# A change to a kernel

A Trainium2 kernel in raw Bass. Each change is traced through the code before it is run; then its result is given, and at the end why.

## The inputs

From the reference program:

~~~python
kernel_name = 'mk_lm_tower_d1_tok_ids256_r4_b7be50'
~~~

The reference program's inputs, by name, type and shape:

~~~text
x: int32 [2, 2048]
L0_tok_ple_table: float32 [32000, 512]
L0_attn_ln_g: float32 [64]
L0_attn_ln_b: float32 [64]
L0_attn_in_w: float32 [256, 64]
L0_attn_conv_w: float32 [128, 4]
L0_attn_conv_b: float32 [128]
L0_attn_out_w: float32 [64, 256]
L0_attn_f_in_w: float32 [256, 128]
L0_attn_f_conv_w: float32 [128, 4]
L0_attn_f_conv_b: float32 [128]
L0_attn_f_xproj_w: float32 [40, 128]
L0_attn_f_dt_w: float32 [128, 8]
L0_attn_f_dt_b: float32 [128]
L0_attn_f_Alog: float32 [128, 16]
L0_attn_f_D: float32 [128]
L0_attn_f_out_w: float32 [128, 128]
L0_attn_b_in_w: float32 [256, 128]
L0_attn_b_conv_w: float32 [128, 4]
L0_attn_b_conv_b: float32 [128]
L0_attn_b_xproj_w: float32 [40, 128]
L0_attn_b_dt_w: float32 [128, 8]
L0_attn_b_dt_b: float32 [128]
L0_attn_b_Alog: float32 [128, 16]
L0_attn_b_D: float32 [128]
L0_attn_b_out_w: float32 [128, 128]
L0_ffn_router_w: float32 [32, 64]
L0_ffn_router_b: float32 [32]
L0_ffn_W1: float32 [32, 64, 16]
L0_ffn_b1: float32 [32, 16]
L0_ffn_W2: float32 [32, 16, 64]
L0_ffn_b2: float32 [32, 64]
~~~

## The kernel

This version passes the check below. Parts that the changes do not touch are left out, as marked.

~~~python
from contextlib import ExitStack
import numpy as np
import concourse.bass as bass
from concourse import mybir
from concourse.alu_op_type import AluOpType as ALU
ACT = mybir.ActivationFunctionType
F32 = mybir.dt.float32
BF16 = mybir.dt.bfloat16
I32 = mybir.dt.int32
AX = mybir.AxisListType.X
P = 128
T = 512
NQ = 4
NR = 4
BIG = float(2.0 ** 120)
EPS = 1e-5
class Chain:
    def __init__(self, eng, sem):
        self.eng, self.sem, self.k = eng, sem, 0
    def mark(self, ins):
        ins.then_inc(self.sem, 1)
        self.k += 1
    def wait(self):
        self.eng.wait_ge(self.sem, self.k)
    def step(self, ins):
        self.mark(ins)
        self.wait()
def build(nc, ins, out):
    x, table = ins["x"], ins["L0_tok_ple_table"]
    B, L = x.shape
    V, HID = table.shape
    DM = ins["L0_attn_ln_g"].shape[0]
    DH = ins["L0_attn_conv_w"].shape[0]
    NS = ins["L0_attn_f_Alog"].shape[1]
    R = ins["L0_attn_f_dt_w"].shape[1]
    E, _, H = ins["L0_ffn_W1"].shape
    SLICE = 3
    NTOK = B * L
    TILES = NTOK // P
    TB = TILES // B
    TC = T // P
    NCH = NTOK // T
    CB = L // T
    NBLK = E * H // P
    UNITS = 2 * NCH
    PADW = L + 6
    DIRS = ("f", "b")
    assert DH == P and NQ * 32 == DH and NR * 4 == NS and 2 * DM == P and B == 2
    def batch(u):
        return u // (2 * CB)
    def way(u):
        return (u % (2 * CB)) // CB
    def chunk(u):
        k = u % (2 * CB)
        return k if k < CB else 2 * CB - 1 - k
    def tile0(u):
        return TB * batch(u) + TC * chunk(u)
    def starts(u):
        return u % CB == 0
    def carries(u):
        return 0 <= u < UNITS and u % CB != CB - 1
    def is_unit(u):
        return 0 <= u < UNITS
    def nth(u):
        return CB * batch(u) + u % CB
    ENDS = {5: 4, 7: 5, 9: 6, 11: 7}
    QUICK = (12, 13, 14)
    LASTS = (4, 5, 6, 7, 12, 13, 14, 15)
    BEGINS = (5, 7, 9, 11, 13, 14, 15, 16)
    def on_dve(u):
        if u == 0:
            return (0, 1, 3)
        return (1, 2, 3) if u in () else (1, 3)
    def on_pool(u):
        return tuple(r for r in range(NR) if r not in on_dve(u))
# ... lines 76 to 86 left out
    def norm_a(u):
        if 1 <= u <= CB:
            return CB + u - 1
        return NCH + nth(ENDS[u]) if u in ENDS else None
    def norm_b(u):
        return norm_a(u - 1)
    with ExitStack() as ctx:
        def sb(name, shape, dt=F32):
            return ctx.enter_context(nc.sbuf_tensor(name, shape, dt))
        sems = {}
        def sem(name):
            if name not in sems:
                sems[name] = ctx.enter_context(nc.semaphore(name))
            return sems[name]
        def wait(eng, name, value):
            if value > 0:
                eng.wait_ge(sem(name), value)
        ps = ctx.enter_context(nc.psum_tensor("ps", [P, 8, T], F32))
        bc_dram = nc.dram_tensor("bc_dram", (UNITS, 2 * NS, T), F32, kind="Internal").ap()
        dt_dram = nc.dram_tensor("dt_dram", (UNITS, P, T), F32, kind="Internal").ap()
        du_dram = nc.dram_tensor("du_dram", (UNITS, P, T), F32, kind="Internal").ap()
# ... lines 108 to 115 left out
        XR = DM + E + 1
# ... lines 117 to 149 left out
        du = sb("du", [P, T])
# ... lines 151 to 166 left out
        def carve(at, *shape, rows=P):
            n = int(np.prod(shape))
            v = staging[0:rows, at:at + n]
            if len(shape) > 1:
                names = "abcd"[:len(shape)]
                v = v.rearrange(f"p ({' '.join(names)}) -> p {' '.join(names)}",
                                **{k: s for k, s in zip(names, shape)})
            return v, at + n
# ... lines 175 to 193 left out
        def flat(ap):
            return ap.rearrange("p a b -> p (a b)")
        def conv_wT(d, k):
            return wT[:, 2 + 4 * d + k, :]
        Y, SHORT, PRE, ZED, LONG = 3, 4, 5, 6, 7
        BANKS = {12: (PRE, LONG, PRE, LONG), 13: (PRE, LONG, PRE, LONG), 14: (PRE, 0, 1, 2), 15: (0, 1, 2, Y)}
        BC_BANKS = {0: 2, 1: LONG, 2: LONG, 3: LONG}
        def b_bank(u, r):
            return Y if (u, r) == (0, 1) else SHORT
        def out_bank(u):
            return SHORT if u == UNITS - 1 else PRE if u in BANKS else LONG
        lg_ps = ps[:, ZED, 256:256 + TC * E].rearrange("p (t e) -> p t e", e=E)
        eq_ps = ps[:, ZED, 384:384 + TC * E].rearrange("p (t e) -> p t e", e=E)
        def stat(n, at, width):
            return ps[:, ZED, 384 + 32 * (n % 2) + at:384 + 32 * (n % 2) + at + width]
        def lnr(n, k, width):
            return lnrs[:, n % 2, k, 0:width]
        def x_of(u):
            return xr[:, u % 4, :]
        def z_of(u):
            return zr[:, u % 4, :]
        def act_at(u, shift):
            at = chunk(u) * T + shift
            return act[:, batch(u), at:at + T]
        def zeds(u):
            return {1: (1, 2), 2: (3, 4), 3: (5, 6)}.get(u, (u + 3,) if u + 3 < UNITS else ())
        def decay_bank(u, r, q):
            return ps[:, (NQ * NR * u + NQ * r + q) % 3, :]
        def scan_nth(u, r, q):
            return NQ * NR * u + NQ * r + q + 1
        def loaded(u):
            return 64 * ((u + 1) // 2)
        def B_loaded(u):
            return 16 * sum(len(on_pool(v)) for v in range(u + 1) if v % 2 == u % 2)
        def xfT_of(u):
            return xfT[:, nth(u) % 2, :]
        def x0_of(tile):
            return x0[:, tile:tile + TC, :]
        A = lambda n: ins["L0_attn_" + n]
        F = lambda n: ins["L0_ffn_" + n]
# ... lines 234 to 264 left out
        FIRST, REST, LATE = 16 * len(first_loads), 16 * len(rest_loads), 16 * len(late_loads)
        WAY = tuple(16 * len(ld) for ld in way_loads)
        block = ctx.enter_context(nc.Block())
        @block.sync
        def _(sp):
# ... lines 270 to 278 left out
            def store_bc(u):
                sp.wait_ge(sem("bc_in_sbuf"), u + 1)
                sp.dma_start(bc_dram[u], bc_sb[:]).then_inc(sem("bc_in_dram"), 16)
            def store_dt(u):
                sp.wait_ge(sem("dt_ready"), u + 1)
                sp.dma_start(dt_dram[u], dt[:]).then_inc(sem("dt_in_dram"), 16)
            def store_du(u):
                sp.wait_ge(sem("du_ready"), u + 1)
                sp.dma_start(du_dram[u], du[:]).then_inc(sem("du_in_dram"), 16)
            def spread(dst, rows):
                return sp.dma_start(dst, rows.unsqueeze(1).broadcast_to([32, 4, T]))
            def first_quarter(q):
                rows = slice(32 * q, 32 * q + 32)
                sp.wait_ge(sem("dt_ready"), 1)
                spread(dtS[:, 0, q, :], dt[rows]).then_inc(sem(f"dt_first_{q}"), 16)
                sp.wait_ge(sem("du_ready"), 1)
                spread(duS[:, 0, q, :], du[rows]).then_inc(sem(f"du_first_{q}"), 16)
            def load_dt(u):
                wait(sp, "decay_ready", NQ * NR * (u - 1))
                sp.wait_ge(sem("dt_in_dram"), 16 * u)
                for q in range(NQ):
                    spread(dtS[:, u % 2, q, :], dt_dram[u][32 * q:32 * q + 32]).then_inc(sem(f"dtS_in_{u % 2}"), 16)
            def load_du(u):
                if u >= 2:
                    sp.wait_ge(sem("dbu_dve"), dve_nth[u - 2, NR - 1])
                if u >= 2:
                    sp.wait_ge(sem("dbu_pool"), pool_nth[u - 2, on_pool(u - 2)[-1]])
                sp.wait_ge(sem("du_in_dram"), 16 * u)
                for q in range(NQ):
                    spread(duS[:, u % 2, q, :], du_dram[u][32 * q:32 * q + 32]).then_inc(sem(f"duS_in_{u % 2}"), 16)
            def four_rows(u, of, r):
                at = NS * of + 4 * r
                return bc_dram[u][at:at + 4].unsqueeze(0).broadcast_to([32, 4, T])
            def load_B(u):
                if u >= 2:
                    sp.wait_ge(sem("dbu_pool"), pool_nth[u - 2, on_pool(u - 2)[-1]])
                sp.wait_ge(sem("bc_in_dram"), 16 * (u + 1))
                for n, r in enumerate(on_pool(u)):
                    sp.dma_start(repB[:, u % 2, n, :], four_rows(u, 0, r)).then_inc(sem(f"repB_in_{u % 2}"), 16)
            def load_C(u):
                wait(sp, "hc_ready", NR * (u - 1))
                sp.wait_ge(sem("bc_in_dram"), 16 * (u + 1))
                for r in range(NR):
                    sp.dma_start(repC[:, u % 2, r, :], four_rows(u, 1, r)).then_inc(sem(f"repC_in_{u % 2}"), 16)
            def store_out(u):
                m = nth(u)
                to = out.rearrange("b (t p) d -> p (b t) d", p=P)[:, tile0(u):tile0(u) + TC, :]
                sp.wait_ge(sem("fin_ready"), m + 1)
                sp.dma_start(to, fin[:]).then_inc(sem("out_done"), 16)
# ... lines 328 to 362 left out
        def _(pool):
            ch = Chain(pool, sem("pool_step"))
            def fill_where(view, pattern, base, fill):
                ch.step(pool.affine_select(out=view, in_=view, compare_op=ALU.not_equal, fill=fill,
                                           base=base, pattern=pattern, channel_multiplier=1))
            ch.step(pool.memset(ident[:], 0.0))
            pool.affine_select(out=ident[:], in_=ident[:], compare_op=ALU.not_equal, fill=1.0, base=0,
                               pattern=[[-1, P]], channel_multiplier=1).then_inc(sem("ident_ready"), 1)
            rows = table.rearrange("v (s d) -> (v s) d", d=DM)
            def gather(t):
                pool.indirect_dma_start(
                    out=x0[:, t, :], out_offset=None, in_=rows,
                    in_offset=bass.IndirectOffsetOnAxis(ap=idx[:, t:t + 1], axis=0),
                ).then_inc(sem(f"gathered_{t // TC}"), 16)
            pool.wait_ge(sem("idx_ready"), 1)
            for t in range(2 * TC):
                gather(t)
            def dt_times_x(u):
                pool.wait_ge(sem("dt_ready"), u + 1)
                if u == 1:
                    for q in range(NQ):
                        pool.wait_ge(sem(f"du_first_{q}"), 16)
                else:
                    pool.wait_ge(sem("du_in_dram"), 16 * (u - 1))
                pool.wait_ge(sem("x_ready"), u + 1)
                pool.tensor_tensor(du[:], dt[:], x_of(u), ALU.mult).then_inc(sem("du_ready"), 1)
            def input_product(u, r):
                if u:
                    pool.wait_ge(sem(f"duS_in_{u % 2}"), loaded(u))
                else:
                    for q in range(NQ):
                        pool.wait_ge(sem(f"du_first_{q}"), 16)
                pool.wait_ge(sem(f"repB_in_{u % 2}"), B_loaded(u))
                wait(pool, "folded", NR * (u - 1) + r + 1)
                row = repB[:, u % 2, on_pool(u).index(r), :].unsqueeze(1).broadcast_to([P, NQ, T])
                pool.tensor_tensor(st[:, r], duS[:, u % 2], row, ALU.mult).then_inc(sem("dbu_pool"), 1)
            def by_c(u, r):
                if r == 0:
                    pool.wait_ge(sem(f"repC_in_{u % 2}"), 64 * (u // 2 + 1))
                pool.wait_ge(sem("scanned"), scan_nth(u, r, NQ - 1))
                if carries(u):
                    pool.wait_ge(sem("carried"), carry_nth[u, r])
                row = repC[:, u % 2, r, :].unsqueeze(1).broadcast_to([P, NQ, T])
                pool.tensor_tensor(st[:, r], st[:, r], row, ALU.mult).then_inc(sem("hc_ready"), 1)
            ch.step(pool.memset(maskf, 0.0))
            fill_where(maskf.rearrange("p n (e h) -> p n e h", h=H),
                       [[-(P // H), NBLK], [-1, P // H], [0, H]], 0, -BIG)
            pool.iota(ranki[:], pattern=[[-1, E]], base=E, channel_multiplier=0).then_inc(sem("consts"), 1)
            for t in range(2 * TC, TILES):
                gather(t)
            for u in range(UNITS):
                if u:
                    by_c(u - 1, NR - 1)
                if u == 0:
                    dt_times_x(1)
                if 2 in on_pool(u):
                    input_product(u, 2)
                if u == 1:
                    dt_times_x(2)
                by_c(u, 0)
                by_c(u, 1)
                if u + 1 < UNITS:
                    input_product(u + 1, 0)
                by_c(u, 2)
                if 0 < u < UNITS - 2:
                    dt_times_x(u + 2)
            u = UNITS - 1
            for q in range(NQ - 1):
                pool.wait_ge(sem("scanned"), scan_nth(u, NR - 1, q))
                pool.tensor_tensor(st[:, NR - 1, q], st[:, NR - 1, q], repC[:, u % 2, NR - 1, :], ALU.mult) \
                    .then_inc(sem("hc_ready"), 1)
        @block.tensor
        def _(pe):
            pe.wait_ge(sem("ident_ready"), 1)
            pe.wait_ge(sem("ids_clamped"), 1)
            pe.transpose(ps[:, 7, 0:TILES], idx_f, ident[0:TILES, 0:TILES]).then_inc(sem("idx_ps"), 1)
            def turn(bank, at, src):
                k, m = src.shape[0], src.shape[1]
                return pe.transpose(ps[0:m, bank, at:at + k], src, ident[0:k, 0:k])
            def write_nought(n, bank):
                for _ in range(n):
                    pe.matmul(ps[:, bank, :], nought[:], nought[:].unsqueeze(1).broadcast_to([P, TC, P]),
                              start=True, stop=True)
# ... lines 446 to 461 left out
            def way_b_weights():
                pe.wait_ge(sem("taps_ready"), 9)
                for k in range(4):
                    mm = turn(3, P * k, dir_taps[:, 1, k])
                mm.then_inc(sem("wT_ps"), 1)
                for d in range(2):
                    turn(4, P * d, dir_ow[:, d])
                    turn(4, 2 * P + DM * d, out_w[:, P * d:P * d + P])
                turn(4, 3 * P, dir_w[:, 1, 1]).then_inc(sem("wT_ps"), 1)
                pe.wait_ge(sem("wT_copied"), 7)
                turn(2, 0, xbc[:, 1])
                turn(2, P, dt_w[:, 1]).then_inc(sem("wT_ps"), 1)
            def dt_weights(d, copies):
                pe.wait_ge(sem("wT_copied"), copies)
                pe.matmul(ps[:, 2 if d else PRE, 2 * P:3 * P], xdt[:, d], dt_wT[:, d], start=True, stop=True) \
                  .then_inc(sem("dtproj_ps"), 1)
            def turn_chunk(n):
                pe.wait_ge(sem("u2_ready"), n + 1)
                wait(pe, "uT_ready", 2 * n)
                if n >= CB:
                    pe.wait_ge(sem("gate_ready"), n if n > CB else CB - 1)
                if n == 2:
                    pe.wait_ge(sem("bc_in_sbuf"), 2)
                for t in range(TC):
                    mm = pe.transpose(ps[:, LONG, t * P:t * P + P], flat(u2d[:, t]), ident[:])
                mm.then_inc(sem("turned"), 1)
# ... lines 488 to 503 left out
            def gate_chunk(n, bank):
                if n == 0:
                    pe.wait_ge(sem("uT_ready"), 2)
                    pe.wait_ge(sem("wT_copied"), 7)
                elif n == 1:
                    pe.wait_ge(sem("bc_in_sbuf"), 4)
                else:
                    pe.wait_ge(sem("act_ready"), CB + 1 if n == CB - 1 else n + 1)
                    pe.wait_ge(sem("gate_ready"), n)
                c = n % CB
                pe.matmul(ps[:, bank, :], gate_wT[:], uT[0:DM, c * T + 3:c * T + 3 + T],
                          start=True, stop=True).then_inc(sem("gate_ps"), 1)
            def conv(u, bank):
                pe.wait_ge(sem("act_ready"), CB * batch(u) + (CB if way(u) else chunk(u) + 1))
                if bank == PRE:
                    pe.wait_ge(sem("dt_ready"), u)
                elif u == 1:
                    pe.wait_ge(sem("x_ready"), 1)
                elif u == 3:
                    pe.wait_ge(sem("act_ready"), 3)
                for k in range(4):
                    mm = pe.matmul(ps[:, bank, :], conv_wT(way(u), k), act_at(u, 6 - k if way(u) else k),
                                   start=(k == 0), stop=(k == 3))
                mm.then_inc(sem("conv_ps"), 1)
            def zed(u, bank, at):
                wait(pe, "z_ready", u)
                if u == 0:
                    pe.wait_ge(sem("act_ready"), 4)
                    pe.wait_ge(sem("wT_late"), 1)
                if bank == ZED:
                    if norm_b(at) is not None and norm_b(at) < NCH:
                        pe.wait_ge(sem("u_added"), norm_b(at) + 1)
                    if at - 1 in ENDS:
                        pe.wait_ge(sem("choice_ready"), nth(ENDS[at - 1]) + 1)
                pe.matmul(ps[:, bank, :], wT[:, 10 + way(u), :], act_at(u, 3), start=True, stop=True) \
                  .then_inc(sem("z_ps"), 1)
            def pre(u):
                pe.wait_ge(sem("x_ready"), u + 1)
                wait(pe, "dt_ready", u)
                pe.wait_ge(sem("dtproj_ready"), min(u, 1) + 1)
                pe.matmul(ps[:, PRE, :], dtproj[:, way(u), :], x_of(u), start=True, stop=True) \
                  .then_inc(sem("pre_ps"), 1)
            def sum_dt(u):
                pe.wait_ge(sem("sp_c"), u + 1)
                pe.matmul(ps[:, PRE, :], ident[:], l_[:], start=True, stop=False)
                pe.matmul(ps[:, PRE, :], minus[:], e_[:], start=False, stop=False)
                pe.matmul(ps[:, PRE, :], ident[:], v_[:], start=False, stop=True).then_inc(sem("dt_ps"), 1)
            def bc(u):
                pe.wait_ge(sem("x_ready"), u + 1)
                if u > 3:
                    pe.wait_ge(sem("dbu_dve"), dve_nth[u - 2, 1])
                elif u == 3:
                    pe.wait_ge(sem("bc_in_sbuf"), 3)
                elif u == 2:
                    pe.wait_ge(sem("x_ready"), 4)
                elif u:
                    pe.wait_ge(sem("uT_ready"), 4)
                else:
                    pe.wait_ge(sem("wT_copied"), 9)
                pe.matmul(ps[0:2 * NS, BC_BANKS.get(u, SHORT), :], wT[:, 15, 2 * NS * way(u):2 * NS * way(u) + 2 * NS], x_of(u),
                          start=True, stop=True).then_inc(sem("bc_ps"), 1)
            def b_rows(u, r):
                if r == 0:
                    pe.wait_ge(sem("wT_late"), 1)
                    pe.wait_ge(sem("rows_ready"), 1)
                elif r == 1 and u == 0:
                    pe.wait_ge(sem("wT_late"), 1)
                elif r == 1:
                    pe.wait_ge(sem("dbu_dve"), dve_nth[u - 1, NR - 1])
                elif r == 2:
                    pe.wait_ge(sem("gated"), u)
                elif u:
                    pe.wait_ge(sem("x0_added"), u)
                else:
                    pe.wait_ge(sem("dbu_dve"), dve_nth[u, 0])
                pe.matmul(ps[:, b_bank(u, r), :], Bw[:, way(u), r, :], x_of(u), start=True, stop=True) \
                  .then_inc(sem("b_ps"), 1)
            def skip_product(u):
                if u:
                    pe.wait_ge(sem("yz_ready"), u)
                else:
                    pe.wait_ge(sem("dbu_dve"), dve_nth[0, 1])
                    pe.wait_ge(sem("skips_ready"), 2)
                pe.matmul(ps[:, Y, :], skip[:, way(u), :], x_of(u), start=True, stop=False, skip_group_check=True)
            def add_nought(n, start=False):
                for _ in range(n):
                    pe.matmul(ps[:, Y, :], nought[:], flat(Bw[:, 0]),
                              start=start, stop=False, skip_group_check=True)
            def sum_states(u, r):
                pe.wait_ge(sem("hc_ready"), NR * u + r + 1)
                for q in range(NQ):
                    mm = pe.matmul(ps[32 * q:32 * q + 32, Y, :], fold[:], st[:, r, q],
                                   start=False, stop=(r == NR - 1), skip_group_check=True)
                mm.then_inc(sem("folded"), 1)
            def way_out(u):
                pe.wait_ge(sem("yz_ready"), u + 1)
                if u and u + 3 < UNITS:
                    pe.wait_ge(sem("bc_in_sbuf"), u + 4)
                elif u + 1 < UNITS:
                    pe.wait_ge(sem("dbu_dve"), dve_nth[u + 1, 1])
                else:
                    pe.wait_ge(sem("dbu_dve"), dve_nth[u, NR - 1])
                pe.matmul(ps[:, SHORT, :], wT[:, 12 + way(u), :], z_of(u), start=True, stop=True) \
                  .then_inc(sem("way_out"), 1)
            def partial(u):
                pe.wait_ge(sem("gated"), u + 1)
                if is_unit(u + 1) and 2 in on_dve(u + 1):
                    pe.wait_ge(sem("dbu_dve"), dve_nth[u + 1, 2])
                if u + 1 < UNITS:
# ... lines 613 to 622 left out
            def turn_normed(u):
                pe.wait_ge(sem("xf_ready"), nth(u) + 1)
                for h in range(TC // 2):
                    mm = pe.transpose(ps[:, ZED, h * P:h * P + P], flat(xf[:, 2 * h:2 * h + 2]), ident[:])
                mm.then_inc(sem("xfT_ps"), 1)
            def logits(u):
                pe.wait_ge(sem("xfT_ready"), 2 * nth(u) + 2)
                if nth(u) == 0:
                    pe.wait_ge(sem("late_in"), LATE)
                for t in range(TC):
                    mm = pe.matmul(lg_ps[:, t], xfT_of(u)[:, t * P:t * P + P], router_wT[:], start=True, stop=True)
                mm.then_inc(sem("logits_ps"), 1)
            def turn_choice(u):
                pe.wait_ge(sem("choice_ready"), nth(u) + 1)
                if u in BANKS:
                    pe.wait_ge(sem("hidden"), NBLK * nth(u))
                elif nth(u):
                    pe.wait_ge(sem("fin_ready"), nth(u))
                else:
                    pe.wait_ge(sem("gate_ready"), NCH)
                for t in range(TC):
                    mm = pe.transpose(ps[0:E, LONG, t * P:t * P + P], oh[:, t], ident[:])
                mm.then_inc(sem("choice_ps"), 1)
            def free_bank(u, k):
                m = nth(u)
                if u < UNITS - 2:
                    if k == 0 and u == QUICK[0]:
                        pe.wait_ge(sem("dt_ready"), UNITS)
                    elif k == 0:
                        pe.wait_ge(sem("fin_ready"), m)
                    elif k == 1 and u == QUICK[0]:
                        pe.wait_ge(sem("fin_ready"), m)
                        pe.wait_ge(sem("choiceT"), 2 * m + 2)
                    elif k == 1:
                        pe.wait_ge(sem("choiceT"), 2 * m + 2)
                    else:
                        pe.wait_ge(sem("hidden"), NBLK * m + k - 1)
                elif u < UNITS - 1:
                    if k == 0:
                        pe.wait_ge(sem("fin_ready"), m)
                    else:
                        pe.wait_ge(sem("scanned"), scan_nth(UNITS - 1, NR - 1, NQ - 1))
                elif k < 3:
                    pe.wait_ge(sem("hidden"), NBLK * m - 3 + k)
                else:
                    pe.wait_ge(sem("yz_ready"), UNITS)
            def hidden(u, k):
                m = nth(u)
                bank = BANKS[u][k] if u in BANKS else LONG
                if u in BANKS:
                    pe.wait_ge(sem("choiceT"), 2 * m + 1)
                    free_bank(u, k)
                elif k == 0:
                    pe.wait_ge(sem("choiceT"), 2 * m + 2)
                else:
                    pe.wait_ge(sem("hidden"), NBLK * m + k)
                pe.matmul(ps[:, bank, :], w1[:, k, :], xfT_of(u), start=True, stop=True) \
                  .then_inc(sem("hidden_ps"), 1)
# ... lines 681 to 697 left out
            def turn_back(u):
                pe.wait_ge(sem("moe_relu"), nth(u) + 1)
                for g in range(TC // 2):
                    mm = pe.transpose(ps[:, out_bank(u), T // 2 + g * P:T // 2 + g * P + P], moeT[:, g * P:g * P + P],
                                      ident[:])
                mm.then_inc(sem("moe_turned"), 1)
# ... lines 704 to 729 left out
            skip_product(0)
            conv(2, PRE)
            zed(0, ZED, 0)
            conv(3, LONG)
# ... lines 734 to 740 left out
            for u in range(1, UNITS):
                second, third = u - 1 in ENDS, u - 2 in ENDS
                if u > 1 and u + 2 < UNITS:
                    pre(u + 2)
                if u - 2 in QUICK:
# ... lines 746 to 856 left out
        def _(sc):
            def exp_ln_tables():
                sc.preload_act_table_set("natural_log_exp_and_others")
            def silu_tables():
                sc.preload_act_table_set("silu_and_others")
# ... lines 862 to 867 left out
            def decay_rates(d):
                sc.wait_ge(sem("alog_ready"), d + 1)
                sc.activation(negA[:, d], negA[:, d], ACT.Exp).then_inc(sem("expA"), 1)
            def out_of_psum(dst, src, name="wT_copied"):
                sc.activation(dst, src, ACT.Copy).then_inc(sem(name), 1)
            def first_abs():
                sc.wait_ge(sem("sp_a"), 1)
                sc.activation(e_[:], ps[:, PRE, :], ACT.Abs, bias=dt_b[:, 0:1]).then_inc(sem("sp_a"), 1)
            def first_plus1():
                sc.wait_ge(sem("sp_e"), 1)
                sc.activation(ga[:], e_[:], ACT.Identity, bias=1.0).then_inc(sem("sp_w"), 1)
            def first_ln():
                sc.wait_ge(sem("sp_w"), 1)
                sc.activation(l_[:], ga[:], ACT.Ln).then_inc(sem("sp_l"), 1)
            def squares(n):
                sc.wait_ge(sem("centred"), n + 1)
                sc.activation(sq[:], xc[:, n % 2], ACT.Square).then_inc(sem("squared"), 1)
            def rsqrt(n):
                w = 2 * TC if n < NCH else TC
                sc.wait_ge(sem("ln_var"), n + 1)
                sc.activation(lnr(n, 0, w), stat(n, 8, w), ACT.Ln).then_inc(sem("ln_log"), 1)
                sc.wait_ge(sem("ln_log"), n + 1)
                sc.activation(lnr(n, 1, w), lnr(n, 0, w), ACT.Exp, scale=-0.5).then_inc(sem("ln_rsqrt"), 1)
            def uT_chunk(n):
                sc.wait_ge(sem("turned"), n + 1)
                if n >= CB:
                    sc.wait_ge(sem("gate_ps"), n - CB + 1)
                at = (n % CB) * T
                for h in range(2):
                    rows = slice(DM * h, DM * h + DM)
                    sc.activation(uT[rows, at + 3 + h:at + 3 + h + T], ps[rows, LONG, :], ACT.Identity,
                                  scale=ln_g[rows, 0:1], bias=ln_b[rows, 0:1]).then_inc(sem("uT_ready"), 1)
            def act_silu(n, bank):
                sc.wait_ge(sem("x_ps"), n + 1)
                at = 3 + (n % CB) * T
                sc.activation(act[:, n // CB, at:at + T], ps[:, bank, :], ACT.Silu, bias=conv_b[:, 0:1]) \
                  .then_inc(sem("act_ready"), 1)
            def gate_silu(n, bank):
                sc.wait_ge(sem("gate_ps"), n + 1)
                sc.activation(gate[:, n * T:n * T + T], ps[:, bank, :], ACT.Silu).then_inc(sem("gate_ready"), 1)
            def conv_silu(u, bank):
                if u >= 4:
                    sc.wait_ge(sem("folded"), NR * (u - 4) + 1)
                    sc.wait_ge(sem("dbu_dve"), dve_nth[u - 4, NR - 1])
                sc.wait_ge(sem("conv_ps"), u + 1)
                sc.activation(x_of(u), ps[:, bank, :], ACT.Silu, bias=conv_b[:, 1 + way(u):2 + way(u)]) \
                  .then_inc(sem("x_ready"), 1)
            def z_silu(u, bank):
                if u >= 4:
                    sc.wait_ge(sem("way_out"), u - 3)
                sc.wait_ge(sem("z_ps"), u + 1)
                sc.activation(z_of(u), ps[:, bank, :], ACT.Silu).then_inc(sem("z_ready"), 1)
            def softplus_in(u):
                d = way(u)
                sc.wait_ge(sem("pre_ps"), u + 1)
                wait(sc, "dt_ready", u)
                sc.activation(v_[:], ps[:, PRE, :], ACT.Relu, bias=dt_b[:, d:d + 1]).then_inc(sem("sp_a"), 1)
                sc.activation(e_[:], ps[:, PRE, :], ACT.Abs, bias=dt_b[:, d:d + 1]).then_inc(sem("sp_a"), 1)
            def softplus_exp(u):
                sc.wait_ge(sem("sp_a"), 2 * u + 2)
                sc.activation(e_[:], e_[:], ACT.Exp, scale=-1.0).then_inc(sem("sp_e"), 1)
            def softplus_plus1(u):
                sc.wait_ge(sem("sp_e"), u + 1)
                sc.activation(ps[:, PRE, :], e_[:], ACT.Identity, bias=1.0).then_inc(sem("sp_w"), 1)
            def softplus_ln(u):
                sc.wait_ge(sem("sp_w"), u + 1)
                sc.activation(l_[:], ps[:, PRE, :], ACT.Ln).then_inc(sem("sp_l"), 1)
            def dt_out(u):
                sc.wait_ge(sem("dt_ps"), u)
                if u == 1:
                    for q in range(NQ):
                        sc.wait_ge(sem(f"dt_first_{q}"), 16)
                else:
                    sc.wait_ge(sem("dt_in_dram"), 16 * (u - 1))
                sc.wait_ge(sem("du_ready"), u)
                sc.activation(dt[:], ps[:, PRE, :], ACT.Copy).then_inc(sem("dt_ready"), 1)
            def bc_out(u):
                sc.wait_ge(sem("bc_ps"), u + 1)
                wait(sc, "bc_in_dram", 16 * u)
                sc.activation(bc_sb[:], ps[0:2 * NS, BC_BANKS.get(u, SHORT), :], ACT.Copy).then_inc(sem("bc_in_sbuf"), 1)
            def decay(u, r, q):
                if u == 0 and r == 0:
                    sc.wait_ge(sem(f"dt_first_{q}"), 16)
                elif r == 0 and q == 0:
                    sc.wait_ge(sem(f"dtS_in_{u % 2}"), loaded(u))
                wait(sc, "scanned", scan_nth(u, r, q) - 3)
                sc.activation(decay_bank(u, r, q), dtS[:, u % 2, q], ACT.Exp,
                              scale=negA[:, way(u), q, r:r + 1]).then_inc(sem("decay_ready"), 1)
            def keep_last(u, r):
                if carries(u):
                    sc.wait_ge(sem("scanned"), scan_nth(u, r, NQ - 1))
                    sc.activation(carry[:, r, :], st[:, r, :, 0 if way(u) else T - 1], ACT.Copy) \
                      .then_inc(sem("carried"), 1)
            def new_x(u):
                sc.wait_ge(sem("attn_ps"), u + 1)
                sc.activation(x0_of(tile0(u)), ps[:, SHORT, 0:TC * DM].rearrange("p (t d) -> p t d", d=DM), ACT.Copy) \
                  .then_inc(sem("x0_added"), 1)
            def normed_out(u):
                sc.wait_ge(sem("xfT_ps"), nth(u) + 1)
                for h in range(2):
                    sc.activation(
                        xfT_of(u)[0:DM, :].rearrange("p (g h t) -> p g h t", h=2, t=P)[:, :, h],
                        ps[DM * h:DM * h + DM, ZED, 0:T // 2].rearrange("p (g t) -> p g t", t=P),
                        ACT.Copy).then_inc(sem("xfT_ready"), 1)
            def choice_mask(u):
                sc.wait_ge(sem("choice_ps"), nth(u) + 1)
                sc.activation(xfT_of(u)[DM:DM + E, :], ps[0:E, LONG, :], ACT.Identity, scale=-1.0, bias=1.0) \
                  .then_inc(sem("choiceT"), 1)
            def choice_rows(u):
                wait(sc, "moe_ps", nth(u))
                sc.activation(ohT[:], ps[0:E, LONG, :], ACT.Copy).then_inc(sem("choiceT"), 1)
            def choice_out(u):
                choice_mask(u)
                choice_rows(u)
            def hidden_relu(u, k):
                sc.wait_ge(sem("hidden_ps"), NBLK * nth(u) + k + 1)
                if u == UNITS - 1:
                    sc.wait_ge(sem("moe_ps"), nth(u))
                sc.activation(hid[:, k, :], ps[:, BANKS[u][k] if u in BANKS else LONG, :], ACT.Relu,
                              bias=b1[:, k:k + 1]).then_inc(sem("hidden"), 1)
            def moe_relu(u):
                sc.wait_ge(sem("moe_ps"), nth(u) + 1)
                sc.activation(moeT[:], ps[:, out_bank(u), 0:T // 2], ACT.Relu).then_inc(sem("moe_relu"), 1)
            def burst(u):
                if 2 <= u <= CB + 1:
                    act_silu(CB + u - 2, LONG)
                if 1 != u < UNITS - 3:
                    conv_silu(u + 3, PRE)
                for v in zeds(u):
                    z_silu(v, ZED)
                    if u < 3 and v % 2 == 1:
                        gate_silu((v + 1) // 2 if u == 1 else 3, LONG)
                    elif u == 1:
                        gate_silu(2, LONG)
                if u == 1:
                    conv_silu(4, PRE)
                if 2 <= u <= CB + 1:
                    gate_silu(CB + u - 2, LONG)
# ... lines 1006 to 1021 left out
            def between(u, p):
                if p == 0:
# ... lines 1024 to 1027 left out
                    if u:
                        keep_last(u - 1, NR - 1)
                    if u != 1 and u + 2 < UNITS:
                        softplus_in(u + 2)
                    if u != 1 and u + 2 < UNITS:
                        softplus_exp(u + 2)
                    if u != 1 and u + 2 < UNITS:
                        softplus_plus1(u + 2)
                    if u != 1 and u + 2 < UNITS:
                        softplus_ln(u + 2)
                if p == 2:
                    if u != 1 and u + 2 < UNITS:
                        bc_out(u + 2)
                if u == 1:
# ... lines 1042 to 1206 left out
        def _(dve):
# ... lines 1208 to 1229 left out
            def way_taps(d):
                dve.wait_ge(sem(f"way_in_{d}"), WAY[d])
                for k in range(4):
                    dve.tensor_scalar(dir_taps[:, d, k, :], dir_w[:, d, 0, :],
                                      conv_w[:, 1 + d, k:k + 1], None, ALU.mult).then_inc(sem("taps_ready"), 1)
            def skips():
                for d in range(2):
                    dve.tensor_scalar(skip[:, d, :], ident[:], dskip[:, d:d + 1], None, ALU.mult) \
                       .then_inc(sem("skips_ready"), 1)
            def fold_and_states():
                ch.mark(dve.tensor_reduce(fold[:], ident[:].rearrange("p (d m) -> p d m", m=4), AX, ALU.add))
                ch.step(dve.tensor_reduce(state_of[:], ident[:].rearrange("p (d m) -> p m d", m=4), AX, ALU.add))
            def pick_rates(d):
                logs = alog[:, d].rearrange("p q (r m) -> p (q r) m", m=4)
                ch.step(dve.tensor_tensor(logs, logs, state_of[:].unsqueeze(1).broadcast_to([P, NQ * NR, 4]), ALU.mult))
                dve.tensor_reduce(negA[:, d].rearrange("p q r -> p (q r)"), logs, AX, ALU.add) \
                   .then_inc(sem("alog_ready"), 1)
            def wide(ap):
                return ap.unsqueeze(2).broadcast_to([P, TC, DM])
            def norm_sum(n, src):
                ch.wait()
                ch.mark(dve.tensor_reduce(stat(n, 0, TC), src, AX, ALU.add))
            def norm_centre(n, src):
                ch.wait()
                dve.scalar_tensor_tensor(xc[:, n % 2], wide(stat(n, 0, TC)), -1.0 / DM, src, ALU.mult, ALU.add) \
                   .then_inc(sem("centred"), 1)
            def norm_square(n):
                dve.wait_ge(sem("centred"), n + 1)
                wait(dve, "ln_var", n)
                dve.tensor_tensor(sq[:], xc[:, n % 2], xc[:, n % 2], ALU.mult).then_inc(sem("squared"), 1)
            def norm_var(n):
                dve.wait_ge(sem("squared"), n + 1)
                ch.step(dve.tensor_reduce(stat(n, 4, TC), sq[:], AX, ALU.add))
                if n < NCH:
                    ch.step(dve.tensor_scalar(stat(n, 8 + TC, TC), stat(n, 4, TC), (1.0 + EPS) / DM, EPS * EPS,
                                              ALU.mult, ALU.add))
                dve.tensor_scalar(stat(n, 8, TC), stat(n, 4, TC), 1.0 / DM, EPS, ALU.mult, ALU.add) \
                   .then_inc(sem("ln_var"), 1)
            def norm_newton(n):
                w = 2 * TC if n < NCH else TC
                dve.wait_ge(sem("ln_rsqrt"), n + 1)
                dve.wait_ge(sem("ln_var"), n + 1)
                r = lnr(n, 1, w)
                ch.step(dve.tensor_tensor(stat(n, 16, w), stat(n, 8, w), r, ALU.mult))
                ch.step(dve.tensor_tensor(stat(n, 16, w), stat(n, 16, w), r, ALU.mult))
                ch.step(dve.scalar_tensor_tensor(stat(n, 24, w), stat(n, 16, w), -3.0, r, ALU.add, ALU.mult))
            def scaled(n, dst, k):
                return dve.scalar_tensor_tensor(dst, xc[:, n % 2], -0.5, wide(stat(n, 24 + TC * k, TC)),
                                                ALU.mult, ALU.mult)
            u_ps = ps[:, ZED, 0:TC * DM].rearrange("p (t d) -> p t d", d=DM)
            def start_u2(n):
                wait(dve, "turned", n)
                ch.mark(scaled(n, u2d[:, :, 0, :], 1))
                ch.wait()
                scaled(n, u2d[:, :, 1, :], 1).then_inc(sem("u2_ready"), 1)
            def start_residual(n):
                wait(dve, "u_added", n)
                ch.step(scaled(n, u_ps, 0))
                src = x0_of(TC * n)
                dve.tensor_tensor(src, u_ps, src, ALU.add).then_inc(sem("u_added"), 1)
            def log1p_error(u):
                dve.wait_ge(sem("sp_l"), u + 1)
                dve.scalar_tensor_tensor(e_[:], ps[:, PRE, :], -1.0, e_[:], ALU.add, ALU.subtract) \
                   .then_inc(sem("sp_c"), 1)
            def way_b_out():
                dve.wait_ge(sem("wT_ps"), 5)
                ch.mark(dve.tensor_copy(flat(wT[:, 6:10, :]), ps[:, 3, :]))
                ch.mark(dve.tensor_copy(flat(wT[:, 12:15, :]), ps[:, 4, 0:3 * P]))
                ch.wait()
                dve.tensor_copy(wT[:, 11, :], ps[:, 4, 3 * P:4 * P]).then_inc(sem("wT_late"), 1)
            def first_softplus_in():
                dve.wait_ge(sem("pre_ps"), 1)
                dve.tensor_scalar(v_[:], ps[:, PRE, :], dt_b[:, 0:1], 0.0, ALU.add, ALU.max) \
                   .then_inc(sem("sp_a"), 1)
            def first_softplus_out():
                dve.wait_ge(sem("sp_e"), 1)
                dve.tensor_tensor(v_[:], v_[:], e_[:], ALU.add).then_inc(sem("sp_ve"), 1)
                dve.wait_ge(sem("sp_ve"), 1)
                dve.wait_ge(sem("sp_w"), 1)
                dve.scalar_tensor_tensor(e_[:], ga[:], -1.0, v_[:], ALU.add, ALU.subtract).then_inc(sem("sp_c"), 1)
                dve.wait_ge(sem("sp_c"), 1)
                dve.wait_ge(sem("sp_l"), 1)
                dve.tensor_tensor(dt[:], l_[:], e_[:], ALU.subtract).then_inc(sem("dt_ready"), 1)
                dve.wait_ge(sem("dt_ready"), 1)
                dve.wait_ge(sem("x_ready"), 1)
                dve.tensor_tensor(du[:], dt[:], x_of(0), ALU.mult).then_inc(sem("du_ready"), 1)
            def rates(d):
                dve.wait_ge(sem("expA"), d + 1)
                ch.wait()
                dve.tensor_scalar(negA[:, d].rearrange("p q r -> p (q r)"), negA[:, d].rearrange("p q r -> p (q r)"),
                                  -1.0, None, ALU.mult).then_inc(sem("rates_ready"), 1)
            def begin_norm(n):
                dve.wait_ge(sem(f"gathered_{n}"), 16 * TC)
                norm_sum(n, x0_of(TC * n))
                norm_centre(n, x0_of(TC * n))
# ... lines 1325 to 1357 left out
            skips()
            ch.mark(dve.tensor_scalar(minus[:], ident[:], -1.0, None, ALU.mult))
            ch.mark(dve.memset(xfT[DM:XR], 1.0))
            ch.mark(dve.memset(w1[XR - 1:XR], 0.0))
# ... lines 1362 to 1371 left out
            def input_product(u, r):
                if u:
                    dve.wait_ge(sem(f"duS_in_{u % 2}"), loaded(u))
                dve.wait_ge(sem("b_ps"), dve_nth[u, r])
                wait(dve, "folded", NR * (u - 1) + r + 1)
                row = ps[:, b_bank(u, r), :].unsqueeze(1).broadcast_to([P, NQ, T])
                dve.tensor_tensor(st[:, r], duS[:, u % 2], row, ALU.mult).then_inc(sem("dbu_dve"), 1)
            def scan(u, r, q):
                if q == 0:
                    if u == 0 and r == 0:
                        pass
                    elif r in on_dve(u):
                        dve.wait_ge(sem("dbu_dve"), dve_nth[u, r])
                    else:
                        dve.wait_ge(sem("dbu_pool"), pool_nth[u, r])
                    if not starts(u):
                        dve.wait_ge(sem("carried"), carry_nth[u - 1, r])
                order = slice(None, None, -1) if way(u) else slice(None)
                first = zero[:, 0:1] if starts(u) else carry[:, r, q:q + 1]
                dve.wait_ge(sem("decay_ready"), scan_nth(u, r, q))
                dve.tensor_tensor_scan(st[:, r, q, order], decay_bank(u, r, q)[:, order], st[:, r, q, order],
                                       first, ALU.mult, ALU.add).then_inc(sem("scanned"), 1)
            def y_by_z(u):
                dve.wait_ge(sem("folded"), NR * u + NR)
                dve.wait_ge(sem("z_ready"), u + 1)
                dve.tensor_tensor(z_of(u), ps[:, Y, :], z_of(u), ALU.mult).then_inc(sem("yz_ready"), 1)
            def by_gate(u):
                at = tile0(u) * P
                dve.wait_ge(sem("way_out"), u + 1)
                wait(dve, "attn_ps", u)
                dve.tensor_tensor(ga[:], ps[:, SHORT, :], gate[:, at:at + T], ALU.mult).then_inc(sem("gated"), 1)
            def add_partial(u):
                to = x0_of(tile0(u))
                dve.wait_ge(sem("attn_ps"), u + 1)
                dve.tensor_tensor(to, ps[:, SHORT, 0:TC * DM].rearrange("p (t d) -> p t d", d=DM), to, ALU.add) \
                   .then_inc(sem("x0_added"), 1)
            def best_expert(u):
                dve.wait_ge(sem("logits_ps"), nth(u) + 1)
                ch.step(dve.tensor_reduce(mx[:, 0], lg_ps, AX, ALU.max))
                ch.mark(dve.tensor_tensor(eq_ps, lg_ps, mx[:, 0].unsqueeze(2).broadcast_to([P, TC, E]), ALU.is_equal))
            def first_best():
                ch.wait()
                ch.step(dve.tensor_tensor(eq_ps, eq_ps, rank[:].unsqueeze(1).broadcast_to([P, TC, E]), ALU.mult))
                ch.mark(dve.tensor_reduce(mx[:, 1], eq_ps, AX, ALU.max))
            def choice(u):
                wait(dve, "choice_ps", nth(u))
                ch.wait()
                dve.tensor_tensor(oh[:], eq_ps, mx[:, 1].unsqueeze(2).broadcast_to([P, TC, E]), ALU.is_equal) \
                   .then_inc(sem("choice_ready"), 1)
            def finish(u):
                m = nth(u)
                dve.wait_ge(sem("moe_turned"), m + 1)
                wait(dve, "out_done", 16 * m)
                bank = out_bank(u)
                dve.tensor_tensor(fin[:].rearrange("p (h g) d -> p h g d", h=2),
                                  ps[:, bank, T // 2:T].rearrange("p (g h d) -> p h g d", h=2, d=DM),
                                  x0_of(tile0(u)).rearrange("p (h g) d -> p h g d", h=2), ALU.add) \
                   .then_inc(sem("fin_ready"), 1)
            def norm_first(n, src):
                if n < NCH:
                    dve.wait_ge(sem(f"gathered_{n}"), 16 * TC)
                    dve.wait_ge(sem("z_ready"), (3, 5, 7, 8)[n - CB])
                else:
                    dve.wait_ge(sem("x0_added"), LASTS[n - NCH] + 1)
                    wait(dve, "choice_ready", n - NCH)
                    dve.wait_ge(sem("z_ready"), min(BEGINS[n - NCH] + 4, UNITS))
                norm_sum(n, src)
            def normed(v):
                scaled(NCH + nth(v), xf[:], 0).then_inc(sem("xf_ready"), 1)
            def norm_source(u):
                n = norm_a(u)
                return x0_of(TC * n if n < NCH else tile0(ENDS[u]))
            def between(u, p):
                if p == 0:
                    if norm_b(u) is not None:
                        norm_var(norm_b(u))
                    if is_unit(u):
                        input_product(u, 1)
                    if is_unit(u) and 2 in on_dve(u):
                        input_product(u, 2)
                    if u != 1 and u + 2 < UNITS:
                        log1p_error(u + 2)
                    if u - 2 in QUICK:
# ... lines 1455 to 1461 left out
                if p == 4:
                    if u - 1 in ENDS:
                        normed(ENDS[u - 1])
                    if is_unit(u - 1):
                        y_by_z(u - 1)
                    if u - 2 in QUICK:
                        first_best()
                    if u - 2 in QUICK:
                        choice(u - 2)
                if p == 5:
                    if is_unit(u - 1):
                        by_gate(u - 1)
                if p == 7:
                    if u == 1:
                        log1p_error(3)
                if p == 7:
                    if u - 1 in ENDS:
                        best_expert(ENDS[u - 1])
                    if u - 1 in ENDS:
                        first_best()
                    if u - 1 in ENDS:
                        choice(ENDS[u - 1])
                if p == 9:
                    if u - 1 in QUICK:
                        norm_first(NCH + nth(u - 1), x0_of(tile0(u - 1)))
                    if u - 1 in QUICK:
                        norm_centre(NCH + nth(u - 1), x0_of(tile0(u - 1)))
                if p == 10:
                    if u - 1 in QUICK:
                        norm_var(NCH + nth(u - 1))
                if p == 11:
                    if 2 <= u <= CB + 1:
                        start_residual(CB + u - 2)
                    if is_unit(u):
                        input_product(u, 3)
                    if u - 1 in QUICK:
                        norm_newton(NCH + nth(u - 1))
                if p == 13:
                    if norm_a(u) is not None:
                        norm_first(norm_a(u), norm_source(u))
                    if u - 1 in QUICK:
                        normed(u - 1)
                if p == 14:
                    if norm_a(u) is not None:
                        norm_centre(norm_a(u), norm_source(u))
                if p == 15:
                    if u - 2 in ENDS:
                        finish(ENDS[u - 2])
                    if u - 2 in QUICK:
                        finish(u - 2)
            def first_product(q):
                dve.wait_ge(sem(f"du_first_{q}"), 16)
                if q == 0:
                    dve.wait_ge(sem("b_ps"), dve_nth[0, 0])
                    dve.wait_ge(sem("dtproj_ready"), 2)
                    dve.wait_ge(sem("wT_copied"), 9)
                name = "dbu_first" if q < NQ - 1 else "dbu_dve"
                dve.tensor_tensor(st[:, 0, q], duS[:, 0, q], ps[:, SHORT, :], ALU.mult).then_inc(sem(name), 1)
                dve.wait_ge(sem(name), q + 1 if q < NQ - 1 else 1)
            def first_unit(p):
# ... lines 1522 to 1545 left out
            dve.wait_ge(sem(f"repC_in_{last % 2}"), 64 * (last // 2 + 1))
            dve.tensor_tensor(st[:, NR - 1, NQ - 1], st[:, NR - 1, NQ - 1], repC[:, last % 2, NR - 1, :], ALU.mult) \
               .then_inc(sem("hc_dve"), 1)
            y_by_z(last)
# ... lines 1550 to 1564 left out
_INS = ["x", "L0_tok_ple_table"] + ["L0_attn_" + n for n in (
# ... lines 1566 to 1569 left out
def kernel(**inputs):
# ... lines 1571 to 1574 left out
    for name in _INS:
        a = np.ascontiguousarray(inputs[name])
        arrays[f"in_{name}"] = a
        aps[name] = nc.dram_tensor(f"in_{name}", a.shape, mybir.dt.from_np(a.dtype), kind="ExternalInput").ap()
    B, L = inputs["x"].shape
    out = nc.dram_tensor("out_h", (B, L, inputs["L0_attn_ln_g"].shape[0]), F32, kind="ExternalOutput").ap()
# ... lines 1581 to 1584 left out
~~~

## The check

Each version is built for the chip and then run in the instruction-level simulator with its race detector on. The run must end, and the outputs must be finite and agree with the reference within bounds. A version can fail by a data race, a semaphore race, a deadlock, NaN or inf, wrong values, a read of memory that it has not written, or a refusal by the build. The simulator fills memory that was never written with NaN and refuses most reads of bytes that still belong to an earlier tile.

## Change 1, to the kernel above

~~~diff
--- before.py
+++ after.py
@@ -377,15 +377,12 @@
             pool.wait_ge(sem("idx_ready"), 1)
             for t in range(2 * TC):
                 gather(t)
-            def dt_times_x(u):
-                pool.wait_ge(sem("dt_ready"), u + 1)
-                if u == 1:
-                    for q in range(NQ):
-                        pool.wait_ge(sem(f"du_first_{q}"), 16)
-                else:
-                    pool.wait_ge(sem("du_in_dram"), 16 * (u - 1))
-                pool.wait_ge(sem("x_ready"), u + 1)
-                pool.tensor_tensor(du[:], dt[:], x_of(u), ALU.mult).then_inc(sem("du_ready"), 1)
+            def second_du():
+                pool.wait_ge(sem("dt_ready"), 2)
+                for q in range(NQ):
+                    pool.wait_ge(sem(f"du_first_{q}"), 16)
+                pool.wait_ge(sem("x_ready"), 2)
+                pool.tensor_tensor(du[:], dt[:], x_of(1), ALU.mult).then_inc(sem("du_ready"), 1)
             def input_product(u, r):
                 if u:
                     pool.wait_ge(sem(f"duS_in_{u % 2}"), loaded(u))
@@ -414,18 +411,14 @@
                 if u:
                     by_c(u - 1, NR - 1)
                 if u == 0:
-                    dt_times_x(1)
+                    second_du()
                 if 2 in on_pool(u):
                     input_product(u, 2)
-                if u == 1:
-                    dt_times_x(2)
                 by_c(u, 0)
                 by_c(u, 1)
                 if u + 1 < UNITS:
                     input_product(u + 1, 0)
                 by_c(u, 2)
-                if 0 < u < UNITS - 2:
-                    dt_times_x(u + 2)
             u = UNITS - 1
             for q in range(NQ - 1):
                 pool.wait_ge(sem("scanned"), scan_nth(u, NR - 1, q))
@@ -517,6 +510,7 @@
                 pe.wait_ge(sem("act_ready"), CB * batch(u) + (CB if way(u) else chunk(u) + 1))
                 if bank == PRE:
                     pe.wait_ge(sem("dt_ready"), u)
+                    pe.wait_ge(sem("du_ready"), u)
                 elif u == 1:
                     pe.wait_ge(sem("x_ready"), 1)
                 elif u == 3:
@@ -540,6 +534,7 @@
             def pre(u):
                 pe.wait_ge(sem("x_ready"), u + 1)
                 wait(pe, "dt_ready", u)
+                wait(pe, "du_ready", u)
                 pe.wait_ge(sem("dtproj_ready"), min(u, 1) + 1)
                 pe.matmul(ps[:, PRE, :], dtproj[:, way(u), :], x_of(u), start=True, stop=True) \
                   .then_inc(sem("pre_ps"), 1)
@@ -939,7 +934,8 @@
                         sc.wait_ge(sem(f"dt_first_{q}"), 16)
                 else:
                     sc.wait_ge(sem("dt_in_dram"), 16 * (u - 1))
-                sc.wait_ge(sem("du_ready"), u)
+                if u == 2:
+                    sc.wait_ge(sem("du_ready"), 2)
                 sc.activation(dt[:], ps[:, PRE, :], ACT.Copy).then_inc(sem("dt_ready"), 1)
             def bc_out(u):
                 sc.wait_ge(sem("bc_ps"), u + 1)
@@ -1391,6 +1387,11 @@
                 dve.wait_ge(sem("decay_ready"), scan_nth(u, r, q))
                 dve.tensor_tensor_scan(st[:, r, q, order], decay_bank(u, r, q)[:, order], st[:, r, q, order],
                                        first, ALU.mult, ALU.add).then_inc(sem("scanned"), 1)
+            def dt_times_x(u):
+                dve.wait_ge(sem("dt_ps"), u)
+                dve.wait_ge(sem("du_in_dram"), 16 * (u - 1))
+                dve.wait_ge(sem("x_ready"), u + 1)
+                dve.tensor_tensor(du[:], ps[:, PRE, :], x_of(u), ALU.mult).then_inc(sem("du_ready"), 1)
             def y_by_z(u):
                 dve.wait_ge(sem("folded"), NR * u + NR)
                 dve.wait_ge(sem("z_ready"), u + 1)
@@ -1471,9 +1472,14 @@
                 if p == 5:
                     if is_unit(u - 1):
                         by_gate(u - 1)
+                if p == 2:
+                    if u == 1:
+                        dt_times_x(2)
                 if p == 7:
                     if u == 1:
                         log1p_error(3)
+                    elif u + 2 < UNITS:
+                        dt_times_x(u + 2)
                 if p == 7:
                     if u - 1 in ENDS:
                         best_expert(ENDS[u - 1])
@@ -1501,6 +1507,9 @@
                         norm_first(norm_a(u), norm_source(u))
                     if u - 1 in QUICK:
                         normed(u - 1)
+                if p == 12:
+                    if u == 1:
+                        dt_times_x(3)
                 if p == 14:
                     if norm_a(u) is not None:
                         norm_centre(norm_a(u), norm_source(u))
~~~

### Trace

1. The hunks, in order.
 - Pool: `dt_times_x` becomes `second_du` (u=1 only; reads `dt` and `x_of(1)`, writes `du`). The calls for 2..15 go.
 - PE: `conv` into PRE and `pre` gain waits on `du_ready`.
 - ScalarE: `dt_out` keeps its `du_ready` wait only for u==2.
 - VectorE: a new `dt_times_x(u)` waits on `dt_ps`, `du_in_dram` and `x_ready`, reads `ps[:, PRE, :]` and `x_of(u)`, writes `du`, increments `du_ready`.
 - VectorE `between`: calls are added at p=2 (u=1, for 2), p=7 (u+2) and p=12 (u=1, for 3).

2. Constants. `LASTS` ends at 15 and `min(BEGINS[..] + 4, UNITS)` fits UNITS=16, so NCH=8 and CB=4. `nth(12)` is 4*1+0 = 4.

3. Is the new operand legal? One PSUM fp32 input, one SBUF fp32 input and an SBUF fp32 output on VectorE, all [128, 512]: one PSUM input only, which the Trainium skill allows. PRE holds dt after `sum_dt(u)`, whose last matmul increments `dt_ps`. `dt_ps` starts at u=1, because `first_softplus_out` makes dt(0) in SBUF. `wait_ge(sem("dt_ps"), u)` therefore has the right count, the one `dt_out` uses. The value equals that of `dt`, since `dt_out` is a copy.

4. `du` writers and readers. For u=1, Pool waits for all four `du_first_q`, so the reads of du(0) have landed. For u=2, VectorE waits `du_in_dram` 16, which is `store_du(1)`, itself behind `du_ready` 2. For u=3 it waits 32, and for u=15 it waits 224. Each store finishes before its source is overwritten. The increments of `du_ready` from VectorE, Pool and VectorE are chained by these waits, so a threshold has one meaning.

5. `dt` after the removed waits. Can `dt_out(1)` overwrite `dt` while VectorE reads it for du(0)? `pre(1)` now waits `du_ready` 1; it leads through `pre_ps` and the softplus chain to `sum_dt(1)` and `dt_ps` 1. That closes it. `dt_out(2)` could overwrite the operand of `second_du`; it waits `du_ready` 2. From u=3 the only reader of `dt` is `store_dt(u-1)`, covered by `dt_in_dram` 16*(u-1).

6. `x_of`. `conv_silu(u)` for u>=4 rewrites slot u%4 after `dbu_dve` for (u-4, 3), issued on VectorE well after `dt_times_x(u-4)`. Slot 1 was read by Pool: `conv(5, PRE)` waits `du_ready` 5. Both hold.

7. Later PE writes to PRE. `pre(u)` and `conv(u, PRE)` wait `du_ready` u, so the operands of du(u-1) have been read. `hidden(12, 0)` also writes PRE, and `free_bank` gives it only `wait_ge(sem("dt_ready"), UNITS)`. Could `dt_times_x(15)` still be reading? It is issued at unit 13, p=7. `hidden(12, 0)` also waits `choiceT` 2*4+1 = 9, which follows `choice_ready` from `choice(12)` at VectorE unit 14, p=4. The Trainium skill gives the VectorE queue as strict FIFO, with the next op not starting until the pipe empties, so the read precedes. Closed.

8. Deadlock. `pre(4)` in PE's unit 2 needs `du_ready` 4, from VectorE unit 1, p=12: an earlier unit. `conv(u+3, PRE)` within unit u needs `dt_times_x(u+2)` at p=7 of the same unit; with ScalarE's `burst` waiting on that conv, decays for scans up to 7 must already be issued. The placement of `burst`, `sum_dt` and `way_out` is left out, so no cycle is shown. Whether VectorE's `between(0, 7)` runs, which would compute du(2) twice, lies in `first_unit`, left out; it remains open.

9. The remaining question: who else touches bank PRE while VectorE reads it? ScalarE's `sc.activation(dt[:], ps[:, PRE, :], ACT.Copy)`. It is released by `dt_ps` u, the same event that releases `dt_times_x(u)`. For u=2, `dt_out` waits `du_ready` 2, which is `second_du`, not du(2), which would be 3. For u>=3 `dt_out` has no `du_ready` wait at all. In the other direction `dt_times_x` has no wait on `dt_ready`; `du_in_dram` 16*(u-1) concerns the preceding unit. So neither waits for the other.

10. Could another chain order them? `x_ready` u+1 comes from `conv_silu(u)`, before the dt of u. The new PE waits collect both readers before the next writer, but do not separate the readers. At u=2, VectorE's read at unit 1, p=2 and `dt_out(2)` are both behind `dt_ps` 2 and otherwise free. None of the printed lines closes it.

11. Do two reads matter? Both cover all 128 partitions and all 512 columns of bank 5. The Trainium skill's PSUM page says that two engines on one bank and quadrant at once raise `PSUM_COLLISION`, ScalarE read against VectorE read included, and that readers get wrong data. The printed kernel separates such reads too. `log1p_error` needs only the result of `softplus_plus1`, yet waits `sp_l`, the end of ScalarE's `Ln` read of PRE. `first_abs` waits `sp_a` 1, the end of VectorE's read of PRE, though it consumes nothing that VectorE wrote. Before the change Pool read `dt` from SBUF, so PRE had one reader at this point.

12. Weighing. The buffers `du`, `dt` and `x_of` and the later writes of PRE are ordered. The unordered pair is `dt_out(u)` on ScalarE against `dt_times_x(u)` on VectorE in bank PRE, at u=2 and from u=4 on: a bank conflict on any schedule where they overlap. The doubt is whether the detector counts two reads; a hidden-order deadlock ranks below. The forecast is a PSUM bank conflict, reported as a data race.

Verdict before the run: it fails with a data race (chance of passing: 29 in 100).

### Result

The version failed with a data race.

~~~text
PsumBankConflict: PSUM bank conflict (core 0): DVE READ(ps) and the earlier Activation READ(ps) both use PSUM bank 5, partitions 0-31, and nothing orders them: the earlier instruction is Activation instruction #94 and engine DVE is only synchronized with Activation instructions through #93.
Prior Instruction I-2636 : ACT Activation wait:S[du_ready]>=2 out=[dt.float32@dt_set:[[512, 128], [1, 512]]] in=[dt.float32@ps_set+2560:[[4096, 128], [1, 512]], 0, 1, 0] func=ActivationFunctionType.Copy  update:S[dt_ready]++1
Current Instruction I-4077 : DVE TensorTensor wait:S[x_ready]>=3 out=[dt.float32@du_set:[[512, 128], [1, 512]]] in=[dt.float32@ps_set+2560:[[4096, 128], [1, 512]], dt.float32@xr_set+1024:[[2048, 128], [1, 512]]] op=AluOpType.mult  update:S[du_ready]++1
~~~

## Trying a fix

Steps 9 to 11 already found this fault. ACT I-2636, Activation #94 with `du_ready`>=2, is `dt_out(2)`; DVE I-4077 with `x_ready`>=3 is `dt_times_x(2)`. Both read bank 5, PRE, after `dt_ps` 2. VectorE knows ScalarE only through #93, so it must additionally wait for `dt_ready` u+1.

~~~diff
--- before.py
+++ after.py
@@ -1389,5 +1389,5 @@
                                        first, ALU.mult, ALU.add).then_inc(sem("scanned"), 1)
             def dt_times_x(u):
-                dve.wait_ge(sem("dt_ps"), u)
+                dve.wait_ge(sem("dt_ready"), u + 1)
                 dve.wait_ge(sem("du_in_dram"), 16 * (u - 1))
                 dve.wait_ge(sem("x_ready"), u + 1)
~~~

`dt_out(u)` raises `dt_ready` to u+1 and itself waits `dt_ps` u, so the new wait orders both reads for every u from 2 to 15. The risk is a deadlock: VectorE now needs `dt_out` at p=2, 7 and 12. `conv(u + 3, PRE)` already needs that copy before `burst`, so a cycle is unlikely, though the placements are left out. Whether `between(0, 7)` runs is also open. Chance of passing: 77 in 100.

The patched version passed the check.

The run confirms that the patched version meets no reported conflict or deadlock (not run on a chip). The patch cures the fault, giving up the overlap of the two reads. The cause's "it must additionally wait" is too strong: the new wait replaces the one on `dt_ps`, implied through `dt_out(u)`, and a `du_ready` 3 wait in `dt_out(2)` would also order the reported pair (not run).

## Why change 1 failed

The rule comes from the message and the Trainium skill's PSUM page: ScalarE and VectorE may not use one bank and quadrant at once, two reads included. Before the change Pool multiplied from `dt` in SBUF after `dt_ready`, so `dt_out` was PRE's one reader here. By that page an overlap on a chip raises an error and mostly returns wrong data, so a chip would be harmed too (not run).

The trace in hindsight. The forecast was right. Steps 9 and 10 decided it.

Step 7 is loose in "the next op not starting until the pipe empties". The Trainium skill's VectorE page adds that a next op that is not held starts earlier. The step's numbers stand: nth(12)=4, `choiceT` 9, `choice(12)` at unit 14. The patched version passed without another wait at `hidden(12, 0)`.

The result settles step 12's doubt: the detector counts read against read. For step 8, the patched version ran to its end, so no deadlock showed with VectorE waiting for `dt_out`. Whether `between(0, 7)` runs is still not printed. Step 8's "p=7 of the same unit" does not hold at u=1, where `dt_times_x(3)` stands at p=12.

To carry over. When a VectorE operand is moved from an SBUF copy to the PSUM bank that the copy was made from, check that the new read and ScalarE's copy are ordered, and do not merely both wait for the matmul that filled the bank. Two reads by different engines of one bank and quadrant also conflict when nothing orders them.
